# A change to a kernel

A Trainium2 kernel in raw Bass. Each change is traced through the code before it is run; then its result is given, and at the end why.

## The inputs

From the reference program:

~~~python
kernel_name = 'mk_decoder_postln_d1_seqx_r4_8b5b1a'
~~~

The reference program's inputs, by name, type and shape:

~~~text
x: float32 [16, 256, 256]
ctx_768: float32 [16, 256, 192]
L0_attn_mu_k: float32 [256]
L0_attn_mu_v: float32 [256]
L0_attn_mu_r: float32 [256]
L0_attn_Wk: float32 [256, 256]
L0_attn_Wv: float32 [256, 256]
L0_attn_Wr: float32 [256, 256]
L0_attn_W_out: float32 [256, 256]
L0_attn_w: float32 [256]
L0_attn_u: float32 [256]
L0_xattn_Wq: float32 [256, 256]
L0_xattn_bq: float32 [256]
L0_xattn_Wk: float32 [192, 256]
L0_xattn_bk: float32 [256]
L0_xattn_Wv: float32 [192, 256]
L0_xattn_bv: float32 [256]
L0_xattn_Wo: float32 [256, 256]
L0_xattn_bo: float32 [256]
L0_ffn_w_gate: float32 [16, 256]
L0_ffn_w1_e: float32 [16, 128, 256]
L0_ffn_w3_e: float32 [16, 128, 256]
L0_ffn_w2_e: float32 [16, 256, 128]
L0_ffn_w1_s: float32 [256, 256]
L0_ffn_w3_s: float32 [256, 256]
L0_ffn_w2_s: float32 [256, 256]
~~~

## The kernel

This version passes the check below. Parts that the changes do not touch are left out, as marked.

~~~python
from contextlib import ExitStack
import numpy as np
import concourse.bass as bass
from concourse import mybir
F32 = mybir.dt.float32
F32R = mybir.dt.float32r
ACT = mybir.ActivationFunctionType
ALU = mybir.AluOpType
AX = mybir.AxisListType
P = 128
L, TOK, D = 16, 256, 256
CKV = 192
CP = CKV // 2
NT = TOK // P
ND = D // P
HEADS, HD = 16, 16
HG = P // HD
E, F = 16, 128
GROUPS, TOPG, TOPK = 4, 2, 4
EG = E // GROUPS
PAIRS = E // 2 + 1
SCALE = float(HD) ** -0.5
CLAMP = 10000.0
EPS = 1e-5
SBUFS = 3
HB = 32
HT = P // HB
NHT = HEADS // HT
WCH = 256
NWCH = 2 * PAIRS * F // WCH
class Step:
    def __init__(self, i, off):
        self.i, self.off = i, off
        self.l = 2 * i + off
        self.half = i + off // 2
        self.par = off % 2
    def plus(self, k):
        return Step(self.i, self.off + k)
class Event:
    def __init__(self, sem, per):
        self.sem, self.per = sem, per
    def at(self, step, k=None):
        return step.l * self.per + (self.per if k is None else k)
def first(step):
    return isinstance(step.l, int) and step.l == 0
TAIL_AT = [1, 2, 3, 4, 5, 6]
ROUTER_AT = [6, 7, 8]
ROUTER_SIGNALS = [0, 7, 13, 13]
VECS = ["mu_k", "mu_v", "mu_r", "w", "u", "bq", "bk"]
def decoder_layer(nc, x, xT, ctxT, vecs, rows, wproj, wctx, wo, w1, w3, w2, wg, ident, sel, sel2, picks, below, out):
    with ExitStack() as ctx:
        def sb(name, shape, dt=F32):
            return ctx.enter_context(nc.sbuf_tensor(name, shape, dt))
        def bank(name):
            return ctx.enter_context(nc.psum_tensor(name, [P, 512], F32))
        def sem(name):
            return ctx.enter_context(nc.semaphore(name))
        def event(name, per=1):
            return Event(sem(name), per)
        Wp = sb("Wp", [P, 5, ND, D])
        WK, WV, WR, WOUT, WQ = range(5)
        Wo = sb("Wo", [P, NHT, D])
        Wc = sb("Wc", [CP, 2, 2, D])
        W13 = sb("W13", [P, 2, 2, ND, 2 * PAIRS * F], F32R)
        late = sb("late", [P, 2 * ND * WCH])
        wraw = late[:, :].rearrange("p (r j c) -> p r j c", r=2, j=ND)
        W2 = sb("W2", [P, 2 * PAIRS, D])
        Wg = sb("Wg", [P, ND, E])
        Wgs = sb("Wgs", [P, 2, ND, E], F32R)
        idn = sb("idn", [P, P])
        selh = sb("selh", [2 * HEADS, NHT, P], F32R)
        sele_raw = sb("sele_raw", [2 * E, E + 1])
        sele = sb("sele", [2 * E, E], F32R)
        pick = sb("pick", [P, 2, 2, P], F32R)
        lower = sb("lower", [P, E, E])
        vec = sb("vec", [P, len(VECS), ND])
        minus_low = sb("minus_low", [2 * E, 1])
        bv_row = sb("bv_row", [P, D])
        bo_row = sb("bo_row", [P, D])
        decay = sb("decay", [P, ND])
        ew = sb("ew", [P, ND])
        eu = sb("eu", [P, ND])
        qb = sb("qb", [P, ND])
        mhalf = sb("mhalf", [P, NT])
        xTs = sb("xTs", [P, 2, ND, TOK])
        xs = sb("xs", [P, NT, D])
        cT = sb("cT", [CP, 2, TOK])
        mix = sb("mix", [P, 3, ND, TOK])
        dx = mix[:, 2]
        ek = sb("ek", [P, ND, TOK])
        ekv = sb("ekv", [P, ND, TOK])
        thr = sb("thr", [P, ND, TOK])
        den = sb("den", [P, ND, TOK])
        num = sb("num", [P, ND, TOK])
        Sd = sb("Sd", [P, ND, TOK])
        Sn = sb("Sn", [P, ND, TOK])
        x1 = sb("x1", [P, NT, D])
        x1T = thr
        x1b = sb("x1b", [P, 2, NT, D])
        QT = sb("QT", [P, 2, ND, TOK], F32R)
        KT = sb("KT", [P, 2, ND, TOK], F32R)
        Vs = sb("Vs", [P, 2, NT, D + HD])
        QK = sb("QK", [P, 2, 2, TOK], F32R)
        Sc = sb("Sc", [P, SBUFS, NT, TOK])
        nmx = sb("nmx", [P, HEADS, NT])
        rs = sb("rs", [P, 2, NT, HEADS])
        rr = sb("rr", [P, NT, 2, HEADS])
        PT = sb("PT", [P, 2, NT, TOK])
        rT = sb("rT", [2 * HEADS, TOK], F32R)
        ao = sb("ao", [P, NHT, TOK])
        gth = sb("gth", [P, NT * E])
        sc = sb("sc", [P, NT, E])
        pair = sb("pair", [P, NT * GROUPS, 6])
        gsum = sb("gsum", [P, NT, GROUPS])
        ggt = sb("ggt", [P, NT, GROUPS, GROUPS])
        geq = sb("geq", [P, NT, GROUPS, GROUPS])
        grank = sb("grank", [P, NT, GROUPS])
        gok = sb("gok", [P, NT, GROUPS])
        msk = sb("msk", [P, NT, E])
        egt = num[:, :, :].rearrange("p t (i j) -> p t i j", i=E)
        eeq = den[:, :, :].rearrange("p t (i j) -> p t i j", i=E)
        erank = sb("erank", [P, NT, E])
        wsel = sb("wsel", [P, NT, E])
        wsum = sb("wsum", [P, NT])
        wrec = sb("wrec", [P, NT])
        x2 = sb("x2", [P, 2, NT, D])
        x2T = sb("x2T", [P, 2, 2, ND, TOK], F32R)
        comb = sb("comb", [P, NT, 2, E])
        high = sb("high", [2 * E, TOK], F32R)
        combT = sb("combT", [2 * E, TOK], F32R)
        yo = late[:, 0:NT * D].rearrange("p (t d) -> p t d", t=NT)
        tg = late[:, NT * D:].rearrange("p (i t) -> p i t", i=2)
        hid = sb("hid", [P, 2, 2, TOK])
        st = sb("st", [P, 3, NT, 6])
        mv = sb("mv", [P, 3, NT, 2])
        vpe = sb("vpe", [P, 3, NT])
        rstd = sb("rstd", [P, 3, NT])
        bG, bU, bC, bY, bS, bT, bO, bM = (bank(n) for n in ("bG", "bU", "bC", "bY", "bS", "bT", "bO", "bM"))
        def cols(b, n=2):
            return b[:, :].rearrange("p (n c) -> p n c", n=n)
        s_att = sem("s_att")
        s_w2 = sem("s_w2")
        s_raw = [sem("s_raw0"), sem("s_raw1")]
        s_high = sem("s_high")
        s_split = sem("s_split")
        s_small = sem("s_small")
# ... lines 147 to 168 left out
        d_rden = event("d_rden", 2)
        d_num = event("d_num")
        d_wkv = event("d_wkv")
        p_wout = event("p_wout")
        d_z1 = event("d_z1")
        d_x1 = event("d_x1")
        g_x1b = event("g_x1b")
        p_x1T = event("p_x1T")
        a_x1T = event("a_x1T")
        p_q = event("p_q")
        a_q = event("a_q")
        d_q = event("d_q")
        p_k = event("p_k")
        a_k = event("a_k")
        d_k = event("d_k")
        p_v = event("p_v")
        d_v = event("d_v")
        d_st = [event(f"d_st{n}") for n in range(3)]
        d_mv = [event(f"d_mv{n}") for n in range(3)]
        d_vpe = [event(f"d_vpe{n}") for n in range(3)]
        g_rstd = [event(f"g_rstd{n}") for n in range(3)]
        p_stack = event("p_stack", HEADS // 2)
        a_stack = event("a_stack", HEADS // 2)
        p_s = event("p_s", HEADS)
        d_clip = event("d_clip", HEADS)
        d_max = event("d_max", HEADS)
        a_exp = event("a_exp", HEADS)
        p_t = event("p_t", HEADS)
        a_pt = event("a_pt", HEADS)
        p_av = event("p_av", HEADS)
        a_o = event("a_o", 2)
        d_rr = event("d_rr")
        p_rT = event("p_rT")
        a_rT = event("a_rT")
        d_rT = event("d_rT")
        p_R = event("p_R", 2)
        d_ao = event("d_ao", 2)
        p_wo = event("p_wo")
        d_z2 = event("d_z2")
        d_x2 = event("d_x2")
        p_x2T = event("p_x2T")
        a_x2T = event("a_x2T")
        d_x2T = event("d_x2T")
        p_gate = event("p_gate")
        a_gate = event("a_gate")
        d_gate = event("d_gate", ROUTER_SIGNALS[-1])
        d_wsel = event("d_wsel")
        d_wsum = event("d_wsum")
        d_wrec = event("d_wrec")
        d_comb = event("d_comb")
        p_comb = event("p_comb")
        a_comb = event("a_comb")
        d_combT = event("d_combT")
        p_g = event("p_g", PAIRS)
        p_u = event("p_u", PAIRS)
        p_c = event("p_c", PAIRS - 1)
        a_tg = event("a_tg", PAIRS)
        d_t1 = event("d_t1", PAIRS)
        d_t2 = event("d_t2", PAIRS)
        d_t3 = event("d_t3", PAIRS - 1)
        p_y = event("p_y", PAIRS)
        d_z3 = event("d_z3")
        d_yo = event("d_yo")
        block = ctx.enter_context(nc.Block())
        def last_bodies(body):
            body(Step(L // 2, -1), B=True, T=True, C=True, F=True)
            body(Step(L // 2, 0), T=True, C=True, F=True)
            body(Step(L // 2, 1), C=True, F=True)
            body(Step(L // 2, 2), F=True)
        def bodies(eng, body):
            body(Step(0, -1), A=True)
            body(Step(0, 0), A=True, B=True)
            body(Step(0, 1), A=True, B=True, T=True)
            body(Step(0, 2), A=True, B=True, T=True, C=True)
            with eng.Fori(1, (L - 2) // 2) as i:
                body(Step(i, 1), A=True, B=True, T=True, C=True, F=True)
                body(Step(i, 2), A=True, B=True, T=True, C=True, F=True)
            last_bodies(body)
        @block.sync
        def _(sp):
            def load_turned(step):
                p = step.par
                if not first(step):
                    sp.wait_ge(g_mix.sem, g_mix.at(step.plus(-1)))
                sp.dma_start(xTs[:, p], xT[bass.ds(step.l, 1)].rearrange("a (j p) t -> p (a j) t", p=P)).then_inc(s_xT[p], 16)
            def load(step):
                if not first(step):
                    sp.wait_ge(d_z1.sem, d_z1.at(step.plus(-1)))
                sp.dma_start(xs[:, :, :], x[bass.ds(step.l, 1)].rearrange("a (t p) d -> p (a t) d", p=P)).then_inc(s_x, 16)
                if not first(step):
                    sp.wait_ge(p_k.sem, p_k.at(step.plus(-1)))
                sp.dma_start(cT[:, :, :], ctxT[bass.ds(step.l, 1)].rearrange("a (j p) t -> p (a j) t", p=CP)).then_inc(s_ctx, 16)
            sp.dma_start(vec[:, :, :], vecs).then_inc(s_vec, 16)
            load_turned(Step(0, 0))
            sp.dma_start(Wp[:, WK], wproj[WK].rearrange("(j p) d -> p j d", p=P)).then_inc(s_wk, 16)
            sp.dma_start(Wp[:, WV:], wproj[WV:].rearrange("w (j p) d -> p w j d", p=P)).then_inc(s_att, 16)
            load(Step(0, 0))
            sp.dma_start(Wc[:, :, :, :], wctx.rearrange("w (j p) d -> p w j d", p=CP)).then_inc(s_att, 16)
            sp.dma_start(idn[:, :], ident).then_inc(s_const, 16)
            sp.dma_start(bv_row[:, :], rows[0]).then_inc(s_const, 16)
            sp.dma_start(bo_row[:, :], rows[1]).then_inc(s_const, 16)
            sp.dma_start(Sc[0:2 * HEADS, 1].rearrange("p t c -> p (t c)"), sel.rearrange("h n c -> h (n c)")).then_inc(s_pick, 16)
            sp.dma_start(sele_raw[:, :], sel2).then_inc(s_const, 16)
            sp.dma_start(lower[:, :, :], below).then_inc(s_const, 16)
            sp.dma_start(Wg[:, :, :], wg.rearrange("(j p) e -> p j e", p=P)).then_inc(s_const, 16)
            sp.dma_start(Wo[:, :, :], wo.rearrange("c p h -> p c h")).then_inc(s_att, 16)
            sp.dma_start(Sc[:, 0].rearrange("p t (n f) -> p (t n) f", f=P), picks.rearrange("n p f -> p n f")).then_inc(s_pick, 16)
            def body(s, A=False, B=False, T=False, C=False, F=False):
                a, f = s.plus(1), s.plus(-3)
                if F:
                    sp.wait_ge(d_yo.sem, d_yo.at(f))
                    sp.dma_start(out[bass.ds(f.l, 1)].rearrange("a (t p) d -> p (a t) d", p=P), yo[:, :, :]).then_inc(s_out, 16)
                if A and not (isinstance(a.l, int) and a.l == L - 1):
                    load_turned(a.plus(1))
                    load(a.plus(1))
            def load_experts(w, src):
                for n in range(w * NWCH, (w + 1) * NWCH):
                    if n >= 2:
                        sp.wait_ge(s_split, n - 1)
                    c = (n - w * NWCH) * WCH
                    sp.dma_start(wraw[:, n % 2], src[:, c:c + WCH].rearrange("(j p) f -> p j f", p=P)).then_inc(s_raw[n % 2], 16)
            load_turned(Step(0, 1))
            load_experts(0, w1)
            load(Step(0, 1))
            load_turned(Step(0, 2))
            load_experts(1, w3)
            sp.dma_start(W2[:, :, :], w2.rearrange("c p h -> p c h")).then_inc(s_w2, 16)
            load(Step(0, 2))
            body(Step(0, 1), A=True, B=True, T=True)
            body(Step(0, 2), A=True, B=True, T=True, C=True)
            with sp.Fori(1, (L - 4) // 2) as i:
                body(Step(i, 1), A=True, B=True, T=True, C=True, F=True)
                body(Step(i, 2), A=True, B=True, T=True, C=True, F=True)
            body(Step((L - 4) // 2, 1), A=True, B=True, T=True, C=True, F=True)
            body(Step((L - 4) // 2, 2), A=True, B=True, T=True, C=True, F=True)
            last_bodies(body)
            sp.wait_ge(s_out, 16 * L)
        @block.tensor
        def _(pe):
            mm = pe.matmul
            def proj(dst, w, src, n):
                for m in range(ND):
                    for j in range(n):
                        last = mm(dst[:, m, :], w[:, j, m * P:(m + 1) * P], src[:, j, :], start=(j == 0), stop=(j == n - 1))
                return last
            def token_proj(dst, w, src, n):
                for t in range(NT):
                    for j in range(n):
                        last = mm(dst[:, t, :], src[:, j, t * P:(t + 1) * P], w[:, j, :], start=(j == 0), stop=(j == n - 1))
                return last
            def turn(dst, src):
                for j in range(ND):
                    for t in range(NT):
                        last = pe.transpose(dst[:, j, t * P:(t + 1) * P], src[:, t, j * P:(j + 1) * P], idn[:, :])
                return last
            M = cols(bM)
            def split(dst, w, x, js, start=True, stop=True):
                terms = [(j, a, b) for j in js for a, b in ((0, 0), (0, 1), (1, 0))]
                for n, (j, a, b) in enumerate(terms):
                    last = mm(dst, w(a, j), x(b, j), start=(start and n == 0), stop=(stop and n == len(terms) - 1))
                return last
            def a_chunk(s, n, t, c):
                if n == 0:
                    if first(s):
                        pe.wait_ge(s_wk, 16)
                    elif c is not None:
                        pe.wait_ge(d_combT.sem, d_combT.at(c))
                    else:
                        pe.wait_ge(d_k.sem, d_k.at(s.plus(-1)))
                    pe.wait_ge(g_mix.sem, g_mix.at(s, 1))
                    proj(M, Wp[:, WK], mix[:, 0], ND).then_inc(p_kvr.sem, 1)
                elif n == 1:
                    if first(s):
                        pe.wait_ge(s_att, 48)
                    pe.wait_ge(g_mix.sem, g_mix.at(s, 2))
                    pe.wait_ge(a_ek.sem, a_ek.at(s))
                    if t is not None:
                        pe.wait_ge(d_rT.sem, d_rT.at(t))
                    proj(M, Wp[:, WV], mix[:, 1], ND).then_inc(p_kvr.sem, 1)
                elif n == 2:
                    pe.wait_ge(g_mix.sem, g_mix.at(s, 3))
                    pe.wait_ge(d_ekv.sem, d_ekv.at(s))
                    if t is not None:
                        pe.wait_ge(d_ao.sem, d_ao.at(t, 1))
                    proj(M, Wp[:, WR], mix[:, 2], ND).then_inc(p_kvr.sem, 1)
                elif n == 8:
                    pe.wait_ge(d_q.sem, d_q.at(s))
                    proj(M, Wc[:, 0], cT, 2).then_inc(p_k.sem, 1)
                elif n == 4:
                    pe.wait_ge(s_ctx, 16 * (s.l + 1))
                    pe.wait_ge(a_thr.sem, a_thr.at(s))
                    if t is not None:
                        pe.wait_ge(d_z2.sem, d_z2.at(t))
                    token_proj(M, Wc[:, 1], cT, 2).then_inc(p_v.sem, 1)
                elif n == 5:
                    pe.wait_ge(d_v.sem, d_v.at(s))
                    if t is not None:
                        pe.wait_ge(d_x2T.sem, d_x2T.at(t))
                    pe.wait_ge(d_wkv.sem, d_wkv.at(s))
                    token_proj(M, Wp[:, WOUT], num, ND).then_inc(p_wout.sem, 1)
                elif n == 6:
                    if first(s):
                        pe.wait_ge(s_const, 16 * 6)
                    pe.wait_ge(d_x1.sem, d_x1.at(s))
                    if t is not None:
                        pe.wait_ge(a_gate.sem, a_gate.at(t))
                    turn(M, x1).then_inc(p_x1T.sem, 1)
                elif n == 7:
                    if first(s):
                        pe.wait_ge(s_qb, 2)
                    pe.wait_ge(a_x1T.sem, a_x1T.at(s))
                    proj(M, Wp[:, WQ], x1T, ND).then_inc(p_q.sem, 1)
            def t_chunk(s, n, a):
                if n == 0:
                    if a is not None:
                        pe.wait_ge(a_ek.sem, a_ek.at(a))
                    else:
                        pe.wait_ge(d_combT.sem, d_combT.at(s.plus(-1)))
                    pe.wait_ge(d_rr.sem, d_rr.at(s))
                    for t in range(NT):
                        last = pe.transpose(bM[0:2 * HEADS, t * P:(t + 1) * P], rr[:, t].rearrange("p a h -> p (a h)"), idn[:, :])
                    last.then_inc(p_rT.sem, 1)
                elif n in (1, 2):
                    pe.wait_ge(d_rT.sem, d_rT.at(s))
                    if n == 1 and a is not None:
                        pe.wait_ge(d_ekv.sem, d_ekv.at(a))
                    elif n == 2 and a is not None:
                        pe.wait_ge(a_thr.sem, a_thr.at(a))
                    elif n == 2:
                        pe.wait_ge(d_ao.sem, d_ao.at(s, 1))
                    for i in range(2):
                        last = mm(M[:, i, :], selh[:, 2 * (n - 1) + i, :], rT[:, :], start=True, stop=True)
                    last.then_inc(p_R.sem, 1)
                elif n == 3:
                    pe.wait_ge(d_ao.sem, d_ao.at(s))
                    token_proj(M, Wo, ao, NHT).then_inc(p_wo.sem, 1)
                elif n == 4:
                    if a is not None:
                        pe.wait_ge(d_v.sem, d_v.at(a))
                    pe.wait_ge(d_x2.sem, d_x2.at(s))
                    turn(M, x2[:, s.par]).then_inc(p_x2T.sem, 1)
                elif n == 5:
                    if a is not None:
                        pe.wait_ge(d_z1.sem, d_z1.at(a))
# ... lines 413 to 417 left out
            def turn_combine(s, a):
                if a is not None:
                    pe.wait_ge(d_k.sem, d_k.at(a))
                else:
                    pe.wait_ge(a_gate.sem, a_gate.at(s))
                pe.wait_ge(d_comb.sem, d_comb.at(s))
                for t in range(NT):
                    last = pe.transpose(bM[0:2 * E, t * P:(t + 1) * P], comb[:, t].rearrange("p a e -> p (a e)"), idn[:, :])
                last.then_inc(p_comb.sem, 1)
            def stack(s, g, c):
                if g == 0:
                    pe.wait_ge(d_q.sem, d_q.at(s))
                    pe.wait_ge(d_k.sem, d_k.at(s))
                    if first(s):
                        pe.wait_ge(s_picked, 2)
                    else:
                        pe.wait_ge(a_stack.sem, a_stack.at(s.plus(-1)))
                else:
                    pe.wait_ge(a_stack.sem, a_stack.at(s, g))
                if c is not None:
# ... lines 438 to 443 left out
            def scores(s, h):
# ... lines 445 to 447 left out
                if h == 0:
                    if not first(s):
                        pe.wait_ge(d_clip.sem, d_clip.at(s.plus(-1)))
                else:
                    pe.wait_ge(d_clip.sem, d_clip.at(s, h))
                r = 64 * m
# ... lines 454 to 456 left out
            def turn_probs(s, h):
                pe.wait_ge(a_exp.sem, a_exp.at(s, h + 1))
                if h:
                    pe.wait_ge(a_pt.sem, a_pt.at(s, h))
                turn(cols(bT), Sc[:, h % SBUFS]).then_inc(p_t.sem, 1)
# ... lines 462 to 474 left out
            def gate(s, k):
                if k == 0:
                    pe.wait_ge(d_x2T.sem, d_x2T.at(s))
                    if not first(s):
                        pe.wait_ge(d_t1.sem, d_t1.at(s.plus(-1)))
                else:
                    pe.wait_ge(d_t1.sem, d_t1.at(s, k))
                for i in range(2):
                    c = (2 * k + i) * F
                    last = split(cols(bG)[:, i, :], lambda a, j: W13[:, 0, a, j, c:c + F], lambda b, j: x2T[:, s.par, b, j, :], range(ND))
                last.then_inc(p_g.sem, 1)
            def up(s, k):
                if k:
                    pe.wait_ge(d_t2.sem, d_t2.at(s, k))
                elif not first(s):
                    pe.wait_ge(d_t2.sem, d_t2.at(s.plus(-1)))
                for i in range(2):
                    c = (2 * k + i) * F
                    last = split(cols(bU)[:, i, :], lambda a, j: W13[:, 1, a, j, c:c + F], lambda b, j: x2T[:, s.par, b, j, :], range(ND))
                last.then_inc(p_u.sem, 1)
# ... lines 495 to 507 left out
            def down(s, k):
                if k == 0:
                    pe.wait_ge(d_t2.sem, d_t2.at(s, 1))
                    if not first(s):
                        pe.wait_ge(d_z3.sem, d_z3.at(s.plus(-1)))
                else:
                    pe.wait_ge(d_t3.sem, d_t3.at(s, k))
                for t in range(NT):
                    for c in range(2):
                        last = mm(cols(bY)[:, t, :], hid[:, k % 2, c, t * P:(t + 1) * P], W2[:, 2 * k + c, :],
                                  start=(k == 0 and t == 0 and c == 0), stop=(k == PAIRS - 1 and c == 1), skip_group_check=True)
                last.then_inc(p_y.sem, 1)
            def body(s, A=False, B=False, T=False, C=False, F=False):
                a, t, c, f = s.plus(1), s.plus(-1), s.plus(-2), s.plus(-3)
                for k in range(PAIRS + 1):
                    h = 2 * k
                    heads = B and h < HEADS
                    if heads and k:
                        scores(s, h)
                    if C and k < PAIRS:
                        gate(c, k)
                    if heads and not k:
                        scores(s, h)
                    if B and k < HEADS // 2 - 1:
                        stack(s, k + 1, (c, k - 1) if C and k > 1 else None)
                    if heads and not C:
                        scores(s, h + 1)
                    if B and 0 < h <= HEADS:
                        turn_probs(s, h - 1)
                    if C and k < PAIRS:
                        up(c, k)
                    if C and k == 0:
                        turn_combine(c, s if B else None)
                    if T and k in TAIL_AT:
                        t_chunk(t, TAIL_AT.index(k), a if A else None)
                    if A and k == 8:
                        a_chunk(a, k, t if T else None, c if C else None)
                    if B and 0 < h <= HEADS:
                        values(s, h - 1)
                    if heads and C:
                        scores(s, h + 1)
                    if C and 0 < k < PAIRS:
                        combine(c, k, s if B else None)
                    if heads:
                        turn_probs(s, h)
                    if C and k:
                        down(c, k - 1)
                    if A and k == PAIRS:
                        stack(a, 0, (c, PAIRS - 1) if C else None)
                    if A and k < 8:
                        a_chunk(a, k, t if T else None, c if C else None)
                    if heads:
                        values(s, h)
# ... lines 561 to 565 left out
            pe.wait_ge(s_w2, 16)
            pe.wait_ge(s_split, 2 * NWCH)
            body(Step(0, 2), A=True, B=True, T=True, C=True)
            with pe.Fori(1, (L - 2) // 2) as i:
# ... lines 570 to 573 left out
        def _(act):
            fn = act.activation
            M = bM[:, :]
            def flat(t):
                return t.rearrange("p a b -> p (a b)")
# ... lines 579 to 610 left out
            def copy_stack(s, g):
                act.wait_ge(p_stack.sem, p_stack.at(s, g + 1))
                if g >= 2:
                    act.wait_ge(p_s.sem, p_s.at(s, 2 * g - 2))
                elif not first(s):
                    act.wait_ge(p_s.sem, p_s.at(s.plus(-1), HEADS - 2 + 2 * g))
                fn(QK[:, g % 2].rearrange("p n t -> p (n t)"), bC[:, :], ACT.Copy).then_inc(a_stack.sem, 1)
            def exps(s, h):
                act.wait_ge(d_max.sem, d_max.at(s, h + 1))
                for t in range(NT):
                    last = fn(Sc[:, h % SBUFS, t, :], Sc[:, h % SBUFS, t, :], ACT.Exp, bias=nmx[:, h, t:t + 1], accum_out=rs[:, s.par, t, h:h + 1])
                last.then_inc(a_exp.sem, 1)
            def copy_probs(s, h):
                act.wait_ge(p_t.sem, p_t.at(s, h + 1))
                if h >= 2:
                    act.wait_ge(p_av.sem, p_av.at(s, h - 1))
                fn(flat(PT[:, h % 2]), bT[:, :], ACT.Copy).then_inc(a_pt.sem, 1)
            def copy_out(s, half):
                act.wait_ge(p_av.sem, p_av.at(s, HEADS // 2 * (half + 1)))
                if half == 0 and not first(s):
                    act.wait_ge(p_wo.sem, p_wo.at(s.plus(-1)))
                fn(flat(ao[:, 2 * half:2 * half + 2, :]), bO[:, :], ACT.Copy).then_inc(a_o.sem, 1)
            def t_chunk(s, n):
                if n == 0:
                    act.wait_ge(p_rT.sem, p_rT.at(s))
                    fn(high[:, :], bM[0:2 * HEADS, 0:TOK], ACT.Copy).then_inc(a_rT.sem, 1)
                elif n == 4:
                    act.wait_ge(p_x2T.sem, p_x2T.at(s))
                    fn(flat(x2T[:, s.par, 0]), M, ACT.Copy).then_inc(a_x2T.sem, 1)
                elif n == 5:
                    act.wait_ge(p_gate.sem, p_gate.at(s))
                    fn(gth[:, :], bM[:, 0:NT * E], ACT.Tanh, scale=0.5).then_inc(a_gate.sem, 1)
            def body(s, A=False, B=False, T=False, C=False, F=False):
                a, t, c, f = s.plus(1), s.plus(-1), s.plus(-2), s.plus(-3)
                for k in range(PAIRS + 1):
                    h = 2 * k
                    heads = B and h < HEADS
                    if C and k < PAIRS:
                        act.wait_ge(p_g.sem, p_g.at(c, k + 1))
                        if k:
                            act.wait_ge(d_t2.sem, d_t2.at(c, k))
                        elif not first(c):
                            act.wait_ge(d_t2.sem, d_t2.at(c.plus(-1)))
                        fn(flat(tg[:, :, :]), bG[:, :], ACT.Tanh, scale=0.5).then_inc(a_tg.sem, 1)
                    if B and k < HEADS // 2 - 1:
                        copy_stack(s, k + 1)
                    if A and k == PAIRS:
                        copy_stack(a, 0)
                    if heads and not C:
                        exps(s, h)
                    if B and 0 < h <= HEADS:
                        copy_probs(s, h - 1)
                    if heads and C:
                        exps(s, h)
                    if T and k in TAIL_AT:
                        t_chunk(t, TAIL_AT.index(k))
                    if B and h in (HEADS // 2, HEADS):
                        copy_out(s, h // (HEADS // 2) - 1)
                    if C and k == 0:
                        act.wait_ge(p_comb.sem, p_comb.at(c))
                        fn(high[:, :], bM[0:2 * E, 0:TOK], ACT.Copy).then_inc(a_comb.sem, 1)
                    if heads and not C:
                        exps(s, h + 1)
                    if heads:
                        copy_probs(s, h)
                    if heads and C:
                        exps(s, h + 1)
                    if A and k < PAIRS:
                        a_chunk(a, k)
            bodies(act, body)
        @block.vector
        def _(dve):
            stt, tt, ts = dve.scalar_tensor_tensor, dve.tensor_tensor, dve.tensor_scalar
            M = cols(bM)
            def flat(t):
                return t.rearrange("p a b -> p (a b)")
            def moments(n, s, src):
                for t in range(NT):
                    last = dve.bn_stats(st[:, n, t, :], src[:, t, :])
                last.then_inc(d_st[n].sem, 1)
                dve.wait_ge(s_zero, 1)
                dve.wait_ge(d_st[n].sem, d_st[n].at(s))
                for t in range(NT):
                    last = dve.bn_aggr(mv[:, n, t, :], st[:, n, t, :])
                last.then_inc(d_mv[n].sem, 1)
                dve.wait_ge(d_mv[n].sem, d_mv[n].at(s))
                ts(vpe[:, n, :], mv[:, n, :, 1], EPS, None, ALU.add).then_inc(d_vpe[n].sem, 1)
            def norm(n, s, src, dst, done):
                dve.wait_ge(g_rstd[n].sem, g_rstd[n].at(s))
                for t in range(NT):
                    last = ts(dst[:, t, :], src[:, t, :], mv[:, n, t, 0:1], rstd[:, n, t:t + 1], ALU.subtract, ALU.mult)
                last.then_inc(done.sem, 1)
            dve.memset(xTs[:, 1], 0.0)
# ... lines 704 to 762 left out
            def clip(s, h):
                if first(s) and h == 0:
                    dve.wait_ge(s_picked, 2)
                dve.wait_ge(p_s.sem, p_s.at(s, h + 1))
                if h >= SBUFS:
                    dve.wait_ge(p_t.sem, p_t.at(s, h - SBUFS + 1))
                elif not first(s):
                    dve.wait_ge(p_t.sem, p_t.at(s.plus(-1)))
                ts(flat(Sc[:, h % SBUFS]), bS[:, :], CLAMP, -CLAMP, ALU.min, ALU.max).then_inc(d_clip.sem, 1)
                dve.wait_ge(d_clip.sem, d_clip.at(s, h + 1))
                dve.tensor_reduce(nmx[:, h, :], Sc[:, h % SBUFS], AX.X, ALU.max, negate=True).then_inc(d_max.sem, 1)
            def low_rows(dst):
                return stt(dst[:, :], high[:, :].bitcast(F32), minus_low[:, :], bM[0:2 * E, 0:TOK], ALU.mult, ALU.add)
# ... lines 776 to 793 left out
            def router(s, part):
                step = [ROUTER_SIGNALS[part]]
                def did(ins):
                    step[0] += 1
                    ins.then_inc(d_gate.sem, 1)
                    return step[0]
                def after(k):
                    dve.wait_ge(d_gate.sem, d_gate.at(s, k))
# ... lines 802 to 804 left out
                        vj = val[:, t, :].rearrange("p (a e) -> p a e", a=1).to_broadcast([P, n, n])
                        vi = val[:, t, :].rearrange("p (e a) -> p e a", a=1).to_broadcast([P, n, n])
                        tt(gt[:, t], vj, vi, ALU.is_gt)
                        last = tt(eq[:, t], vj, vi, ALU.is_equal)
                    k = did(last)
                    after(k)
                    for t in range(NT):
                        last = tt(eq[:, t], eq[:, t], lower[:, 0:n, 0:n], ALU.mult)
                    after(did(last))
                    after(did(tt(gt.rearrange("p t i j -> p (t i j)"), gt.rearrange("p t i j -> p (t i j)"),
                                 eq.rearrange("p t i j -> p (t i j)"), ALU.add)))
                    did(dve.tensor_reduce(rank, gt.rearrange("p t i j -> p (t i) j"), AX.X, ALU.add))
                if part == 0:
                    dve.wait_ge(a_gate.sem, a_gate.at(s))
                    after(did(ts(flat(sc[:, :, :]), gth[:, :], 0.5, 0.5, ALU.mult, ALU.add)))
                    for n, (i, j) in enumerate([(0, 1), (0, 2), (0, 3), (1, 2), (1, 3), (2, 3)]):
                        last = tt(pair[:, :, n:n + 1], v[:, :, i:i + 1], v[:, :, j:j + 1], ALU.add)
                    after(did(last))
                    after(did(dve.tensor_reduce(gsum[:, :, :].rearrange("p t g -> p (t g)"), pair[:, :, :], AX.X, ALU.max)))
                    ranks(gsum, ggt[:, :, :, :], geq[:, :, :, :], grank[:, :, :].rearrange("p t g -> p (t g)"), GROUPS)
                elif part == 1:
                    after(step[0])
                    after(did(ts(gok[:, :, :], grank[:, :, :], float(TOPG) - 0.5, 2.0, ALU.is_lt, ALU.mult)))
                    m4 = msk[:, :, :].rearrange("p t (g e) -> p (t g) e", e=EG)
                    g4 = gok[:, :, :].rearrange("p t (g a) -> p (t g) a", a=1).to_broadcast([P, NT * GROUPS, EG])
                    after(did(tt(m4, v, g4, ALU.mult)))
                    ranks(msk, egt, eeq, erank[:, :, :].rearrange("p t e -> p (t e)"), E)
                else:
                    after(step[0])
                    for t in range(NT):
                        last = stt(wsel[:, t, :], erank[:, t, :], float(TOPK) - 0.5, sc[:, t, :], ALU.is_lt, ALU.mult,
                                   accum_out=wsum[:, t:t + 1])
                    last.then_inc(d_wsel.sem, 1)
                    dve.wait_ge(d_wsel.sem, d_wsel.at(s))
                    ts(wrec[:, :], wsum[:, :], 1e-6, None, ALU.add).then_inc(d_wsum.sem, 1)
                    dve.wait_ge(d_wsum.sem, d_wsum.at(s))
                    dve.reciprocal(wrec[:, :], wrec[:, :]).then_inc(d_wrec.sem, 1)
                    dve.wait_ge(d_wrec.sem, d_wrec.at(s))
                    for t in range(NT):
                        for n in range(2):
                            last = ts(comb[:, t, n, :], wsel[:, t, :], wrec[:, t:t + 1], None, ALU.mult)
                    last.then_inc(d_comb.sem, 1)
                assert step[0] == ROUTER_SIGNALS[part + 1], step[0]
            def hidden_gate(s, k):
                dve.wait_ge(a_tg.sem, a_tg.at(s, k + 1))
                t1 = flat(tg[:, :, :])
                stt(t1, t1, 1.0, bG[:, :], ALU.add, ALU.mult).then_inc(d_t1.sem, 1)
            def hidden_up(s, k):
                dve.wait_ge(d_t1.sem, d_t1.at(s, k + 1))
                dve.wait_ge(p_u.sem, p_u.at(s, k + 1))
                if k >= 2:
                    dve.wait_ge(p_y.sem, p_y.at(s, k - 1))
                elif not first(s):
                    dve.wait_ge(p_y.sem, p_y.at(s.plus(-1)))
                tt(flat(hid[:, k % 2]), flat(tg[:, :, :]), bU[:, :], ALU.mult).then_inc(d_t2.sem, 1)
            def hidden_combine(s, k):
                h = flat(hid[:, k % 2])
                dve.wait_ge(p_c.sem, p_c.at(s, k))
                dve.wait_ge(d_t2.sem, d_t2.at(s, k + 1))
                tt(h, h, bC[:, :], ALU.mult).then_inc(d_t3.sem, 1)
            def last_sum(s):
                dve.wait_ge(p_y.sem, p_y.at(s))
                if not first(s):
                    dve.wait_ge(s_out, 16 * s.l)
                stt(yo[:, :, :], cols(bY), 0.5, x2[:, s.par], ALU.mult, ALU.add).then_inc(d_z3.sem, 1)
            def body(s, A=False, B=False, T=False, C=False, F=False):
                a, t, c, f = s.plus(1), s.plus(-1), s.plus(-2), s.plus(-3)
                for k in range(PAIRS + 1):
                    h = 2 * k
                    heads = B and h < HEADS
                    if heads:
                        clip(s, h)
                    if A and k == 6:
                        norm(0, a, x1, x1, d_x1)
                    if T and k == TAIL_AT[3] + 1:
                        norm(1, t, x2[:, t.par], x2[:, t.par], d_x2)
                    if F and k == 2:
                        norm(2, f, yo[:, :, :], yo[:, :, :], d_yo)
                    if C and k < PAIRS:
                        hidden_gate(c, k)
                        hidden_up(c, k)
                    if C and k == 0:
                        dve.wait_ge(a_comb.sem, a_comb.at(c))
                        low_rows(combT).then_inc(d_combT.sem, 1)
                    if T and k == 0:
                        t_chunk(t, 0)
                    if T and k == TAIL_AT[0]:
                        dve.wait_ge(a_rT.sem, a_rT.at(t))
                        low_rows(rT).then_inc(d_rT.sem, 1)
                    if T and k in TAIL_AT[1:]:
                        t_chunk(t, TAIL_AT.index(k))
                    if F and k == 0:
                        last_sum(f)
                    if heads:
                        clip(s, h + 1)
                    if C and 0 < k < PAIRS:
                        hidden_combine(c, k)
                    if F and k == 1:
                        dve.wait_ge(d_z3.sem, d_z3.at(f))
                        moments(2, f, yo[:, :, :])
                    if T and k == TAIL_AT[3]:
                        dve.wait_ge(d_z2.sem, d_z2.at(t))
                        moments(1, t, x2[:, t.par])
                    if A and k == 8:
                        a_chunk(a, k)
                    if T and k in ROUTER_AT:
                        router(t, ROUTER_AT.index(k))
                    if A and k < 8:
                        a_chunk(a, k)
            bodies(dve, body)
        @block.gpsimd
        def _(pool):
            def rsqrt(n, s):
                pool.wait_ge(d_vpe[n].sem, d_vpe[n].at(s))
                pool.tensor_tensor(rstd[:, n, :], vpe[:, n, :], mhalf[:, :], ALU.pow).then_inc(g_rstd[n].sem, 1)
            def split_experts(w):
                for n in range(w * NWCH, (w + 1) * NWCH):
                    c = (n - w * NWCH) * WCH
                    pool.wait_ge(s_raw[n % 2], 16 * (n // 2 + 1))
                    pool.tensor_copy(W13[:, w, 0, :, c:c + WCH], wraw[:, n % 2]).then_inc(s_high, 1)
                    pool.wait_ge(s_high, n + 1)
                    pool.tensor_tensor(W13[:, w, 1, :, c:c + WCH], wraw[:, n % 2], W13[:, w, 0, :, c:c + WCH].bitcast(F32),
                                       ALU.subtract).then_inc(s_split, 1)
            def mixes(s):
                pool.wait_ge(s_xT[s.par], 16 * (s.half + 1))
                now, before = xTs[:, s.par], xTs[:, 1 - s.par]
                if not first(s):
                    pool.wait_ge(p_kvr.sem, p_kvr.at(s.plus(-1)))
                pool.tensor_tensor(dx, now, before, ALU.subtract).then_inc(g_dx.sem, 1)
                pool.wait_ge(g_dx.sem, g_dx.at(s))
                for m in range(3):
                    mu = vec[:, m, :].rearrange("p (j a) -> p j a", a=1).to_broadcast([P, ND, TOK])
                    if m == 2:
                        pool.wait_ge(g_dmix.sem, g_dmix.at(s, 2))
                    pool.tensor_tensor(mix[:, m], dx, mu, ALU.mult).then_inc(g_dmix.sem, 1)
                    pool.wait_ge(g_dmix.sem, g_dmix.at(s, m + 1))
                    pool.tensor_tensor(mix[:, m], mix[:, m], before, ALU.add).then_inc(g_mix.sem, 1)
            def sums(s):
                pool.wait_ge(a_ek.sem, a_ek.at(s))
                pool.wait_ge(d_ekv.sem, d_ekv.at(s))
                by = eu[:, :].rearrange("p (j a) -> p j a", a=1).to_broadcast([P, ND, TOK])
                pool.tensor_tensor(den[:, :, :], ek[:, :, :], by, ALU.mult).then_inc(g_den.sem, 1)
                pool.tensor_tensor(num[:, :, :], ekv[:, :, :], by, ALU.mult).then_inc(g_den.sem, 1)
                pool.wait_ge(g_den.sem, g_den.at(s, 2))
                pool.tensor_tensor(den[:, :, :], den[:, :, :], Sd[:, :, :], ALU.add).then_inc(g_den.sem, 1)
                pool.tensor_tensor(num[:, :, :], num[:, :, :], Sn[:, :, :], ALU.add).then_inc(g_den.sem, 1)
                pool.wait_ge(g_den.sem, g_den.at(s))
                by = decay[:, :].rearrange("p (j a) -> p j a", a=1).to_broadcast([P, ND, TOK])
                pool.tensor_tensor(Sd[:, :, :], Sd[:, :, :], by, ALU.mult).then_inc(g_state.sem, 1)
                pool.tensor_tensor(Sn[:, :, :], Sn[:, :, :], by, ALU.mult).then_inc(g_state.sem, 1)
                pool.wait_ge(g_state.sem, g_state.at(s, 2))
                pool.tensor_tensor(Sd[:, :, :], Sd[:, :, :], ek[:, :, :], ALU.add).then_inc(g_state.sem, 1)
                pool.tensor_tensor(Sn[:, :, :], Sn[:, :, :], ekv[:, :, :], ALU.add).then_inc(g_state.sem, 1)
            def body(s, A=False, B=False, T=False, C=False, F=False, mix_next=True, experts=None):
                a, t, c, f = s.plus(1), s.plus(-1), s.plus(-2), s.plus(-3)
                if F:
                    rsqrt(2, f)
                if A:
                    sums(a)
                if experts is not None:
                    split_experts(experts)
                if T:
                    rsqrt(1, t)
                if A:
                    rsqrt(0, a)
                    pool.wait_ge(d_x1.sem, d_x1.at(a))
                    if T:
                        pool.wait_ge(d_z2.sem, d_z2.at(t))
                    for n in range(NT):
                        last = pool.tensor_tensor(x1b[:, a.par, n, :], x1[:, n, :], bo_row[:, :], ALU.add)
                    last.then_inc(g_x1b.sem, 1)
                    if mix_next:
                        mixes(a.plus(1))
            pool.wait_ge(s_zero, 1)
            pool.wait_ge(s_vec, 16)
            pool.wait_ge(s_decay, 1)
            mixes(Step(0, 0))
            body(Step(0, -1), A=True)
            body(Step(0, 0), A=True, B=True, experts=0)
            body(Step(0, 1), A=True, B=True, T=True, experts=1)
            body(Step(0, 2), A=True, B=True, T=True, C=True)
            with pool.Fori(1, (L - 4) // 2) as i:
                body(Step(i, 1), A=True, B=True, T=True, C=True, F=True)
                body(Step(i, 2), A=True, B=True, T=True, C=True, F=True)
            body(Step((L - 4) // 2, 1), A=True, B=True, T=True, C=True, F=True)
            body(Step((L - 4) // 2, 2), A=True, B=True, T=True, C=True, F=True, mix_next=False)
            last_bodies(body)
def kernel(**inputs):
    import concourse.bacc as _bacc
    from concourse.bass_utils import run_bass_kernel_spmd as _run
    a = {k: np.asarray(v) for k, v in inputs.items()}
    at, xa, ff = "L0_attn_", "L0_xattn_", "L0_ffn_"
    def column(v):
        return v.reshape(ND, P).T
    def padded_rows(w):
        w = w.reshape(HEADS, HD, D)
        return np.concatenate([w, np.zeros_like(w)], axis=1).reshape(NHT, P, D)
    p = np.arange(P)
    same = (p[:, None] // HD % 2 == p[None, :] // 64) & (p[:, None] % HD == p[None, :] % HD)
    block = p[None, :] // HD % 4
    picks = np.stack([same & (block % 2 == 0), same & (block % 2 == 1), same & (block < 2), same & (block >= 2)]).astype(np.float32)
    arrays = {
        "x": a["x"],
        "xT": a["x"].transpose(0, 2, 1),
        "ctxT": a["ctx_768"].transpose(0, 2, 1),
        "vecs": np.stack([column(a[at + "mu_k"]), column(a[at + "mu_v"]), column(a[at + "mu_r"]), column(a[at + "w"]),
                          column(a[at + "u"]), column(a[xa + "bq"]), column(a[xa + "bk"])], axis=1),
        "rows": np.stack([np.broadcast_to(a[xa + "bv"], (P, D)), np.broadcast_to(a[xa + "bo"], (P, D))]),
        "wproj": np.stack([a[at + "Wk"].T, a[at + "Wv"].T, a[at + "Wr"].T, a[at + "W_out"].T, a[xa + "Wq"]]),
        "wctx": np.stack([a[xa + "Wk"], a[xa + "Wv"]]),
        "wo": padded_rows(a[xa + "Wo"]),
        "w1": np.concatenate([a[ff + "w1_s"], a[ff + "w1_e"].reshape(E * F, D)]).T,
        "w3": np.concatenate([a[ff + "w3_s"], a[ff + "w3_e"].reshape(E * F, D)]).T,
        "w2": np.concatenate([a[ff + "w2_s"].T.reshape(2, P, D), a[ff + "w2_e"].transpose(0, 2, 1)]),
        "wg": a[ff + "w_gate"].T,
        "ident": np.eye(P, dtype=np.float32),
        "sel": (np.arange(2 * HEADS)[:, None, None] % HEADS == HT * np.arange(NHT)[None, :, None] + p[None, None, :] // HB).astype(np.float32),
        "sel2": np.concatenate([np.concatenate([np.eye(E), np.zeros((E, 1))], 1), np.concatenate([np.eye(E), np.ones((E, 1))], 1)]).astype(np.float32),
        "picks": picks,
        "below": np.ascontiguousarray(np.broadcast_to(np.tril(np.ones((E, E), np.float32), -1), (P, E, E))),
    }
    nc = _bacc.Bacc("TRN2", target_bir_lowering=False, num_devices=1)
    args = []
    for name, v in arrays.items():
        arrays[name] = v = np.ascontiguousarray(v)
        args.append(nc.dram_tensor(name, v.shape, mybir.dt.from_np(v.dtype), kind="ExternalInput").ap())
    out = nc.dram_tensor("out", (L, TOK, D), F32, kind="ExternalOutput").ap()
    decoder_layer(nc, *args, out)
    return _run(nc, [arrays], core_ids=[0]).results[0]["out"]
~~~

## The check

Each version is built for the chip and then run in the instruction-level simulator with its race detector on. The run must end, and the outputs must be finite and agree with the reference within bounds. A version can fail by a data race, a semaphore race, a deadlock, NaN or inf, wrong values, a read of memory that it has not written, or a refusal by the build. The simulator fills memory that was never written with NaN and refuses most reads of bytes that still belong to an earlier tile.

## Change 1, to the kernel above

~~~diff
--- before.py
+++ after.py
@@ -28,6 +28,7 @@
 NHT = HEADS // HT
 WCH = 256
 NWCH = 2 * PAIRS * F // WCH
+SPLIT_BY = [0, 3, 10, 12, 15, 2 * NWCH]
 class Step:
     def __init__(self, i, off):
         self.i, self.off = i, off
@@ -281,19 +282,23 @@
                 if A and not (isinstance(a.l, int) and a.l == L - 1):
                     load_turned(a.plus(1))
                     load(a.plus(1))
-            def load_experts(w, src):
-                for n in range(w * NWCH, (w + 1) * NWCH):
+            def load_experts(until):
+                for n in range(SPLIT_BY[SPLIT_BY.index(until) - 1], until):
+                    src = w3 if n >= NWCH else w1
                     if n >= 2:
                         sp.wait_ge(s_split, n - 1)
-                    c = (n - w * NWCH) * WCH
+                    c = n % NWCH * WCH
                     sp.dma_start(wraw[:, n % 2], src[:, c:c + WCH].rearrange("(j p) f -> p j f", p=P)).then_inc(s_raw[n % 2], 16)
             load_turned(Step(0, 1))
-            load_experts(0, w1)
+            load_experts(SPLIT_BY[1])
             load(Step(0, 1))
+            load_experts(SPLIT_BY[2])
+            load_experts(SPLIT_BY[3])
             load_turned(Step(0, 2))
-            load_experts(1, w3)
+            load(Step(0, 2))
+            load_experts(SPLIT_BY[4])
+            load_experts(SPLIT_BY[5])
             sp.dma_start(W2[:, :, :], w2.rearrange("c p h -> p c h")).then_inc(s_w2, 16)
-            load(Step(0, 2))
             body(Step(0, 1), A=True, B=True, T=True)
             body(Step(0, 2), A=True, B=True, T=True, C=True)
             with sp.Fori(1, (L - 4) // 2) as i:
@@ -917,9 +922,9 @@
             def rsqrt(n, s):
                 pool.wait_ge(d_vpe[n].sem, d_vpe[n].at(s))
                 pool.tensor_tensor(rstd[:, n, :], vpe[:, n, :], mhalf[:, :], ALU.pow).then_inc(g_rstd[n].sem, 1)
-            def split_experts(w):
-                for n in range(w * NWCH, (w + 1) * NWCH):
-                    c = (n - w * NWCH) * WCH
+            def split_experts(until):
+                for n in range(SPLIT_BY[SPLIT_BY.index(until) - 1], until):
+                    w, c = n // NWCH, n % NWCH * WCH
                     pool.wait_ge(s_raw[n % 2], 16 * (n // 2 + 1))
                     pool.tensor_copy(W13[:, w, 0, :, c:c + WCH], wraw[:, n % 2]).then_inc(s_high, 1)
                     pool.wait_ge(s_high, n + 1)
@@ -980,8 +985,11 @@
             pool.wait_ge(s_decay, 1)
             mixes(Step(0, 0))
             body(Step(0, -1), A=True)
-            body(Step(0, 0), A=True, B=True, experts=0)
-            body(Step(0, 1), A=True, B=True, T=True, experts=1)
+            split_experts(SPLIT_BY[1])
+            body(Step(0, 0), A=True, B=True, experts=SPLIT_BY[2])
+            split_experts(SPLIT_BY[3])
+            body(Step(0, 1), A=True, B=True, T=True, experts=SPLIT_BY[4])
+            split_experts(SPLIT_BY[5])
             body(Step(0, 2), A=True, B=True, T=True, C=True)
             with pool.Fori(1, (L - 4) // 2) as i:
                 body(Step(i, 1), A=True, B=True, T=True, C=True, F=True)
~~~

### Trace

1. The diff, in order.
 - Hunk 1 adds `SPLIT_BY = [0, 3, 10, 12, 15, 2 * NWCH]`, a Python list.
 - Hunk 2 rewrites `load_experts` on the sync queue. It touches `wraw` halves `n % 2`, `s_raw[n % 2]`, the wait on `s_split`, and the source choice `w1`/`w3`.
 - The same hunk interleaves five load groups with `load_turned(Step(0, 1))`, `load(Step(0, 1))`, `load_turned(Step(0, 2))` and `load(Step(0, 2))`. The `W2` load stays after the experts.
 - Hunk 3 rewrites `split_experts` on gpsimd, touching `W13`, `wraw`, `s_high` and `s_split`.
 - Hunk 4 places the five split groups inside and between the first pool bodies.

2. Constants. `PAIRS = E // 2 + 1` is 9, so `NWCH = 2 * 9 * 128 // 256` is 9 and `SPLIT_BY` is [0, 3, 10, 12, 15, 18]. All entries are distinct, so `SPLIT_BY.index(until)` is unambiguous. The groups are 0..2, 3..9, 10..11, 12..14 and 15..17, which cover 0..17 once each.

3. Do the indices still name the same bytes? For n = 0: w = 0, c = 0, source `w1`. For n = 8: w = 0, c = 2048, and columns 2048..2303 end exactly at 2304. For n = 9: `n // NWCH` is 1, c = 0, and `src = w3 if n >= NWCH else w1` picks `w3`. For n = 17: w = 1, c = 2048. The group 3..9 crosses from `w1` to `w3` inside both loops in the same way. This suspicion closes with `w, c = n // NWCH, n % NWCH * WCH`.

4. Is a `wraw` half overwritten while the pool still reads it? Load n waits `sp.wait_ge(s_split, n - 1)`. A count of n - 1 covers chunks 0..n-2, and chunk n-2 was the previous user of that half. For n = 2 it is s_split >= 1, for n = 9 it is >= 8, for n = 17 it is >= 16. The pool reads after `s_raw[n % 2]` reaches `16 * (n // 2 + 1)`: chunk 2 needs 32 on `s_raw[0]`, chunk 17 needs 144 on `s_raw[1]`. At most one transfer per semaphore is in flight, because the wait above separates two uses of a parity. The Trainium skill's DMA page asks for the full 16 per transfer and warns about two transfers in flight sharing a semaphore; that warning is met here. The rule also says how far ahead the sync queue may run: two chunks past what has been split.

5. Now the orders of the two queues.
 Sync: `load_turned(1)`, chunks 0..2, `load(1)`, chunks 3..9, chunks 10..11, `load_turned(2)`, `load(2)`, chunks 12..14, chunks 15..17, `W2`, then `body(Step(0, 1))`, which issues `load_turned(3)` and `load(3)`.
 Pool: `mixes(0)`; `body(0,-1)` with sums(0), rsqrt(0, 0), `x1b`, `mixes(1)`; split 0..2; `body(0,0)` with sums(1), split 3..9, rsqrt, `x1b`, `mixes(2)`; split 10..11; `body(0,1)` with sums(2), split 12..14, rsqrt twice, `x1b`, `mixes(3)`; split 15..17.
 Each queue blocks at its first unmet wait.

6. First group. `mixes(1)` needs `xTs[:, 1]`, whose load precedes the experts on sync. Chunk 2 waits s_split >= 1, which the pool gives in split 0..2, right after `mixes(1)`. Nothing in that path waits on sync beyond chunks 0..2. Then `load(1)` waits `d_z1.at` and `p_k.at` for step 0. On the printed lines these come from the pass with A for step 0, whose pool share, sums(0) and rsqrt(0, 0), is already done. The interiors of `a_chunk` on other engines are partly left out.

7. Second and third groups. Chunk 3 needs s_split >= 2, and the pool stands at 3. Chunks 4..9 follow as split 3..9 advances. Does `mixes(2)` hang? It needs `load_turned(2)`, behind chunks 10 and 11. Chunk 10 waits s_split >= 9 and chunk 11 waits >= 10. After split 3..9 the count is exactly 10, and it precedes `mixes(2)` on the pool. `load_turned(2)` itself waits `g_mix` of step 1, already given. The group of two fits the lead of two, so it closes there.

8. Fourth group. `load(2)` waits `d_z1` and `p_k` of step 1, whose pool inputs in `body(0,0)` are sums(1) and rsqrt(0, 1). Chunk 12 waits s_split >= 11, chunk 13 >= 12, chunk 14 >= 13. Split 10..11 gives 12, and sums(2) precedes split 12..14, in which chunk 12 raises it to 13. The group completes with s_split = 15.

9. Last group: does the same lead hold? Sync reaches chunk 15 (needs s_split >= 14), chunk 16 (>= 15) and chunk 17 (>= 16). At the end of split 12..14 the count is 15, so chunks 15 and 16 issue and chunk 17 blocks until chunk 15 is split. Split of chunk 15 is in `split_experts(SPLIT_BY[5])`, after the whole of `body(Step(0, 1), ..., experts=SPLIT_BY[4])`.

10. What does the pool wait for before that? In `body(0,1)`, `a = s.plus(1)` is step 2 and `mix_next` is True, so `mixes(a.plus(1))` is `mixes` of step 3. Step(0, 3) has `half = 0 + 3 // 2 = 1` and `par = 1`. It begins with `pool.wait_ge(s_xT[s.par], 16 * (s.half + 1))`, that is s_xT[1] >= 32. `load_turned(1)` contributed 16. The second 16 is `load_turned(Step(0,3))`, issued in sync's `body(Step(0, 1))` by `load_turned(a.plus(1))`. That line stands after `load_experts(SPLIT_BY[5])`.

11. Could anything else supply it? `load_turned(2)` increments `s_xT[0]`, not `s_xT[1]`. `s_split` is raised only by `split_experts` in the printed pool code. So sync waits for s_split 16 with 15 present, and the pool waits for s_xT[1] 32 with 16 present. Each needed increment lies behind the other queue's wait. Three chunks, 15..17, all still unsplit when the pool waits for the load behind them, do not fit a lead of two.

12. The rest. PE then waits on `s_split` 2 * NWCH = 18 before `body(0, 2)`, so it stalls as well, and `s_out` never reaches 16 * L. No buffer is shared differently: `late` is used as `yo` and `tg` only from the C and F parts, after that PE wait.

13. Weighing. The indices, the buffer reuse and the first four groups close. The circular wait of steps 9 to 11 follows from program order on two queues and holds on every schedule, with no earlier race found. The forecast is that the run stops with sync at chunk 17 and the pool at the start of `mixes(3)`.

Verdict before the run: it deadlocks (chance of passing: 2 in 100).

### Result

The version deadlocked.

~~~text
DeadlockException: Deadlock detected!
simulate(): machine quiescent with 6 timeline(s) still parked — deadlock:
  Core 0: SP waits for PL, PL waits for SP.
  The program has branches, so an instruction said to be still to come may never run.
  Core 0: SP is stuck at I-113 (DMACopy, kernel.py:291): s_split (Sem105) is 15 and must be >= 16. PL I-7794 (TensorTensor, kernel.py:931) would add 1, but comes 9 instructions after I-7778, where PL is stuck; 2 more instructions would add to it.
  Core 0: PL is stuck at I-7778 (EventSemaphore, just before kernel.py:938): s_xT1 (Sem117) is 16 and must be >= 32. SP I-116 (DMACopy, kernel.py:254) would add 16, but comes 2 instructions after I-113, where SP is stuck; 2 more instructions would add to it.
  Core 0: PE is stuck at I-896 (EventSemaphore, just before kernel.py:333): s_w2 (Sem101) is 0 and must be >= 16. SP I-114 (DMACopy, kernel.py:301) would add 16, but comes 1 instruction after I-113, where SP is stuck.
  Core 0: ACT is stuck at I-4640 (Activation, kernel.py:659): p_g (Sem191) is 0 and must be >= 1. PE I-908 (Matmult, kernel.py:333) would add 1, but comes 12 instructions after I-896, where PE is stuck; 53 more instructions would add to it.
  Core 0: DVE is stuck at I-5941 (EventSemaphore, just before kernel.py:776): p_s (Sem161) is 32 and must be >= 33. PE I-912 (Matmult, kernel.py:460) would add 1, but comes 15 instructions after I-896, where PE is stuck; 63 more instructions would add to it.
~~~

## Trying a fix

Steps 9 to 11 found this fault: SP holds chunk 17 at `s_split` 15 of 16, and PL holds `mixes` of step 3 at `s_xT1` 16 of 32, each increment behind the other's wait. PE, ACT and DVE only follow. The bound 15 in `SPLIT_BY` leaves three chunks for a lead of two.

~~~diff
--- before.py
+++ after.py
@@ -29,5 +29,5 @@
 WCH = 256
 NWCH = 2 * PAIRS * F // WCH
-SPLIT_BY = [0, 3, 10, 12, 15, 2 * NWCH]
+SPLIT_BY = [0, 3, 10, 12, 16, 2 * NWCH]
 class Step:
     def __init__(self, i, off):
~~~

The pool now reaches `s_split` 16 before `mixes` of step 3, so chunks 16 and 17, `W2` and `load_turned(Step(0, 3))` can all issue. Chunks 12 to 15 need at most 14, which their own group supplies after `load(Step(0, 2))`. Both queues take their bounds from the same list, so chunk order and buffer reuse stay as they were. The remaining risk is a fault in the left-out lines that the stop at step 3 hid. Chance of passing: 94 in 100.

The patched version passed the check.

The run confirms that moving chunk 15 into the fourth group cures the deadlock, and no fault hidden behind it appeared; the patched version was not run on a chip. All five groups and their interleaving remain. It gives up a little of the placement: the pool now splits chunk 15 inside `body(Step(0, 1), ...)`, before `mixes` of step 3. The printed lines show no other group to mend.

## Why change 1 failed

The rule comes from `sp.wait_ge(s_split, n - 1)`: the loader may run two chunks past the split count, so at most two chunks may stay unsplit when the pool waits for a load placed after them. Before the change, `experts=0` split the first nine chunks inside `body(Step(0, 0), ...)` and `experts=1` the last nine inside `body(Step(0, 1), ...)`, so all 18 were split ahead of `mixes` of step 3.

A chip would hang too: both waits are semaphore waits in in-order instruction streams, and the code prints no other increment that could meet them. The Trainium skill's page on hangs names unsatisfiable semaphore waits as a usual cause.

The trace in hindsight. The forecast was right, by the real cause; steps 9 to 11 decided it. Step 12's PE stall is real, but its reason is not the first one met: "PE then waits on `s_split` 2 * NWCH = 18" names the second wait, and PE stops one line earlier, at `pe.wait_ge(s_w2, 16)`, with `s_w2` at 0. Step 6 left the interiors of `a_chunk` open; that the failing run reached chunk 17 and `mixes` of step 3 settles the first four groups as passable, and the patched version's pass agrees.

To carry over. When a two-buffer load stream is cut into groups placed between other work on two in-order queues, find each wait of the consumer that only a later instruction of the loader can meet. Count the chunks placed before that instruction on the loader's queue that the consumer has not yet released at its wait, over all groups together. More than the lead of two is a deadlock; a long group is safe when enough of it is released before the wait.
